# A change to a kernel

A Trainium2 kernel in raw Bass. Each change is traced through the code before it is run; then its result is given, and at the end why.

## The inputs

From the reference program:

~~~python
kernel_name = 'mk_audio_tower_d1_tok_aud1d768_r4_2fd6ad'
~~~

The reference program's inputs, by name, type and shape:

~~~text
x: float32 [64, 4000]
L0_tok_conv_w0: float32 [128, 1, 10]
L0_tok_ln_g0: float32 [128]
L0_tok_ln_b0: float32 [128]
L0_tok_conv_w1: float32 [128, 128, 3]
L0_tok_ln_g1: float32 [128]
L0_tok_ln_b1: float32 [128]
L0_tok_conv_w2: float32 [128, 128, 3]
L0_tok_ln_g2: float32 [128]
L0_tok_ln_b2: float32 [128]
L0_tok_conv_w3: float32 [128, 128, 3]
L0_tok_ln_g3: float32 [128]
L0_tok_ln_b3: float32 [128]
L0_tok_conv_w4: float32 [128, 128, 3]
L0_tok_ln_g4: float32 [128]
L0_tok_ln_b4: float32 [128]
L0_tok_conv_w5: float32 [128, 128, 2]
L0_tok_ln_g5: float32 [128]
L0_tok_ln_b5: float32 [128]
L0_tok_conv_w6: float32 [128, 128, 2]
L0_tok_ln_g6: float32 [128]
L0_tok_ln_b6: float32 [128]
L0_tok_fln_g: float32 [128]
L0_tok_fln_b: float32 [128]
L0_tok_proj_w: float32 [128, 192]
L0_tok_proj_b: float32 [192]
L0_attn_Wq: float32 [192, 192]
L0_attn_bq: float32 [192]
L0_attn_Wk: float32 [192, 192]
L0_attn_bk: float32 [192]
L0_attn_Wv: float32 [192, 192]
L0_attn_bv: float32 [192]
L0_attn_Wo: float32 [192, 192]
L0_attn_bo: float32 [192]
L0_ffn_router_w: float32 [192, 8]
L0_ffn_w_gate: float32 [8, 192, 192]
L0_ffn_w_up: float32 [8, 192, 192]
L0_ffn_w_down: float32 [8, 192, 192]
L0_ffn_ws_gate: float32 [192, 768]
L0_ffn_ws_up: float32 [192, 768]
L0_ffn_ws_down: float32 [768, 192]
L0_ffn_sg_w: float32 [192, 1]
L0_ffn_sg_b: float32 [1]
~~~

## The kernel

This version passes the check below. Parts that the changes do not touch are left out, as marked.

~~~python
from contextlib import ExitStack
from typing import NamedTuple
import concourse.bass as bass
import numpy as np
from concourse import mybir
F32 = mybir.dt.float32
BF16 = mybir.dt.bfloat16
ALU = mybir.AluOpType
ACT = mybir.ActivationFunctionType
AX = mybir.AxisListType
P = 128
CLIPS, SAMPLES, FRAMES = 64, 4000, 12
TAPS0, STRIDE0 = 10, 5
HALF_START = 1920
HALF_SAMPLES = 2005
CHUNK = 20
CHUNK_SAMPLES = STRIDE0 * (CHUNK - 1) + TAPS0
CHUNK_STEP = STRIDE0 * CHUNK
ITERS = 10
RING0, RING1, STEP2 = 40, 20, 10
BATCH_T = 8
TAPS = {1: 3, 2: 3, 3: 3, 4: 3, 5: 2, 6: 2}
TILES = {3: 49, 4: 24, 5: 12, 6: 6}
BLOCK0 = {1: 0, 2: 3, 3: 6, 4: 9, 5: 12, 6: 14}
BLOCKS, EARLY_BLOCKS = 16, 6
EPS = 1e-5
E, HEADS, HD = 192, 12, 16
TOK = CLIPS * FRAMES
TT, NT = 96, 8
FT, NF = 128, 6
HALF = TOK // 2
EXPERTS = 8
HC, ROUTED_HC = 18, 12
SLOTS = [(1, 0, 4, 0), (2, 4, 4, 1), (1, 4, 4, 0), (2, 8, 2, 1),
         (1, 8, 4, 0), (1, 12, 4, 0), (2, 0, 4, 0), (1, 16, 4, 0)]
NS = len(SLOTS)
C1_SLOT = [0, 2, 4, 5, 7]
C2_FIRST, C2_MID, C2_LAST = 6, 1, 3
BANK = [0, 1, 2, 0, 1, 2, 0, 1]
BANK_USED = [2, 2, 5, 3, 3, 3, 3, 3]
BATCH = {0: 1, 2: 2, 3: 3, 5: 4, 6: 5}
FIRST_SLOTS = [s for s in range(NS) if SLOTS[s][3] == 0]
CH_STAGE, CH_TURN, CH_COPY, CH_GRAM, CH_QUAD, CH_SPLIT = (
    {0: 2, 3: 3}, {1: 2, 4: 3}, {2: 2, 5: 3}, {2: 2, 5: 3}, {3: 2, 6: 3}, {4: 2, 7: 3})
SPLIT_STEPS = 5
CONSTS = 5
TOK_CONSTS = 3
ATT_LOADS = 14
QKV_GROUPS = 16
CHUNK_ORDER = list(range(ROUTED_HC, HC)) + list(range(ROUTED_HC))
DOWN_BLOCKS = ROUTED_HC // 3 * 4 + HC - ROUTED_HC
DOWN = [(list(range(ROUTED_HC, HC)), list(range(DOWN_BLOCKS - (HC - ROUTED_HC), DOWN_BLOCKS)), 2 * (HC - ROUTED_HC))]
# ... lines 53 to 55 left out
def ffn_order():
    out, down = [], 0
    for v in range(2 * HC):
        out.append(("hidden", v))
        if down < len(DOWN) and DOWN[down][2] + 1 <= v:
            out.append(("down", down))
            down += 1
    return out + [("down", d) for d in range(down, len(DOWN))]
FFN_ORDER = ffn_order()
def number(i, s):
    if isinstance(i, int) and i == 0:
        return FIRST_SLOTS.index(s)
    return i * NS + (s - (NS - len(FIRST_SLOTS)))
# ... lines 69 to 81 left out
def group(i, s):
    first = isinstance(i, int) and i == 0
    if first and s not in FIRST_SLOTS:
        return None
    layer, t0, tiles, back = SLOTS[s]
    n = number(i, s)
    used = n - BANK_USED[s]
    if first:
        same = [number(0, z) for z in FIRST_SLOTS if z < s and BANK[z] == BANK[s]]
        used = same[-1] if same else None
    par = n % 2 if first else s % 2
    if layer == 1:
        q = t0 // 4
        inputs = [(2 * t - 2) % RING0 for t in range(t0, t0 + 4)]
        if q == 4:
            free = (number(i, C2_FIRST),)
        elif first:
            free = ()
        else:
            free = (number_before(i, C2_FIRST) if q == 0 else number(i, C2_MID if q < 3 else C2_LAST),)
        return Group(n, 1, inputs, RING0, t0, tiles, BANK[s], par, (), used, free, 5 * i + q + 1)
    inputs = [(2 * m - 1) % RING1 for m in range(t0, t0 + tiles)]
    q = (2 * (t0 + tiles - 1) + 1) // 4
    fed = number(i, C1_SLOT[q]) if back == 0 else number_before(i, C1_SLOT[q])
    return Group(n, 2, inputs, RING1, (i - back) * STEP2 + t0, tiles, BANK[s], par, (fed,), used, (), None)
def number_before(i, s):
    if isinstance(i, int):
        return number(i - 1, s)
    return i * NS + (s - (NS - len(FIRST_SLOTS)) - NS)
BEFORE_TAIL = len(FIRST_SLOTS) + NS * (ITERS - 1)
def tail():
# ... lines 113 to 121 left out
    order = []
    while todo:
        best = None
        for k, (layer, t, tiles) in enumerate(todo):
# ... lines 126 to 138 left out
        _, k, need = best
        layer, t, tiles = todo.pop(k)
        n = BEFORE_TAIL + len(order)
        base = STEP2 * (ITERS - 1) if layer == 2 else 0
        if layer == 2:
            inputs = [(2 * m - 1) % RING1 for m in range(t, t + tiles)]
        else:
            inputs = [2 * m + (layer == 3) for m in range(t, t + tiles)]
        order.append(Group(n, layer, inputs, RING1 if layer == 2 else 0, base + t, tiles,
                           (2 + len(order)) % 3, n % 2, (need,), n - 3, (), None))
        for m in range(tiles):
            made[layer, base + t + m] = n
    return order
TAIL = tail()
GROUPS = BEFORE_TAIL + len(TAIL)
def back(i, s, d):
    if isinstance(i, int) and i == 0:
        at = FIRST_SLOTS.index(s) - d
        return group(0, FIRST_SLOTS[at]) if at >= 0 else None
    z = (s - d) % NS
    if z <= s:
        return group(i, z)
    if isinstance(i, int):
        return group(i - 1, z)
    g = group(i, z)
    less = lambda v: None if v is None else v - NS
    return g._replace(n=number_before(i, z), fed=tuple(map(less, g.fed)), bank_free=less(g.bank_free),
                      out_free=tuple(map(less, g.out_free)),
                      out=g.out - STEP2 if g.layer == 2 else g.out)
def audio_tower(nc: bass.Bass, x, conv_w, w0_rows, pick_term, shift, columns, ident, ident_b, proj, proj_b, wq, wk, wv, wo,
                router, gate, up, down, clip_rows, clip_mask, head_rows, rank, out):
    with ExitStack() as ctx:
        def sb(name, shape, dt=F32):
            return ctx.enter_context(nc.sbuf_tensor(name, shape, dt))
        def sem(name):
            return ctx.enter_context(nc.semaphore(name))
# ... lines 175 to 179 left out
        w0 = sb("w0", [P, P])
# ... lines 181 to 185 left out
        w0T = sb("w0T", [P, TAPS0])
        gram = sb("gram", [TAPS0, TAPS0])
        shift_sb = sb("shift_sb", [TAPS0, 2 * CHUNK_STEP])
        gband = sb("gband", [CHUNK_SAMPLES, CHUNK * TAPS0])
        col = sb("col", [P, 16])
        id_f = sb("id_f", [P, P])
        id_b = sb("id_b", [P, P], BF16)
        neg_half, eps = sb("neg_half", [P, CHUNK]), sb("eps", [P, 4])
        stage = sb("stage", [P, 2, CHUNK_SAMPLES])
        stageT = sb("stageT", [CHUNK_SAMPLES, P])
        quad = sb("quad", [P, CHUNK, TAPS0])
        var0 = sb("var0", [P, CHUNK])
        vare0 = sb("vare0", [P, CHUNK])
        rstd0 = sb("rstd0", [P, CHUNK])
# ... lines 200 to 237 left out
        heads_out = sb("heads_out", [TT, E])
        logits = sb("logits", [P, NF, EXPERTS + 1])
        prob, key, first, second, gates = (sb(n, [P, NF, EXPERTS]) for n in ("prob", "key", "first", "second", "gates"))
        small = sb("small", [P, 8, NF])
        silu = sq[:, :, 0:HALF]
        ps = ctx.enter_context(nc.psum_tensor("ps", [P, 8, 512], F32))
        prod = [ps[:, b, :] for b in range(3)]
        turn = ps[:, 3, :]
        c0_ps = ps[:, 4:6, :]
        term_ps = ps[:, 6, :].bitcast(BF16)
        chunk_ps = ps[:, 7, :]
        x_in, w0_in, cw_in, cw2_in, col_in = (sem(n) for n in ("x_in", "w0_in", "cw_in", "cw2_in", "col_in"))
        consts = sem("consts")
        w0_step = sem("w0_step")
        w0_turned, gram_made, gband_made, gband_ready = (
            sem(n) for n in ("w0_turned", "gram_made", "gband_made", "gband_ready"))
        cmean_step, cw_ready = sem("cmean_step"), sem("cw_ready")
        staged, stage_turned, stage_copied, gram_x = (
            sem(n) for n in ("staged", "stage_turned", "stage_copied", "gram_x"))
        quad_made, var0_made, vare0_made, rstd0_made, split_step = (
            sem(n) for n in ("quad_made", "var0_made", "vare0_made", "rstd0_made", "split_step"))
        terms_turned, terms_copied, conv0_done, act0_done = (
            sem(n) for n in ("terms_turned", "terms_copied", "conv0_done", "act0_done"))
# ... lines 261 to 282 left out
        def window(c):
            s = stage[:, c, :]
            return bass.AP(tensor=s.tensor, offset=s.offset, ap=[list(s.ap[0]), [STRIDE0, CHUNK], [1, TAPS0]])
        def tiles(buf, first, n):
            return buf[:, bass.ds(first * P, n * P)] if not isinstance(first, int) else buf[:, first * P:(first + n) * P]
        def wait(eng, s, value):
            if not isinstance(value, int) or value > 0:
                eng.wait_ge(s, value)
        def qkv_copy(g, copy):
            b = (4 + g) % 8
            if g < 12:
                dst, t = (qT if g < 6 else kT), g % 2
                return copy(dst[:, (g % 6) // 2, HALF * t:HALF * t + HALF], ps[:, b, 0:HALF])
            return copy(vext[:, 2 * (g - 12):2 * (g - 12) + 2, :, 0:HD],
                        ps[0:TT, b, 0:2 * E].rearrange("p (a h d) -> p a h d", h=HEADS, d=HD))
        moved = nc.dram_tensor("moved", (TOK, E), F32).ap()
# ... lines 299 to 332 left out
        def _(pe):
            def chunk_turn(c, par):
                pe.wait_ge(staged, c + 1)
                wait(pe, quad_made, c)
                nc.tensor.transpose(chunk_ps[0:CHUNK_SAMPLES, 0:P], stage[:, par, :], id_f[:, :]).then_inc(stage_turned, 1)
            def chunk_gram(c):
                pe.wait_ge(stage_copied, c + 1)
                nc.tensor.matmul(chunk_ps[:, P:P + CHUNK * TAPS0], stageT[:, :], gband[:, :],
                                 start=True, stop=True).then_inc(gram_x, 1)
            def batch_turn(b, m, chunks):
                pe.wait_ge(split_step, SPLIT_STEPS * chunks)
                wait(pe, terms_copied, m)
                t0 = BATCH_T * (b % 5)
                for k in range(BATCH_T // 2):
                    last = nc.tensor.transpose(term_ps[:, P * k:P * k + P],
                                               terms[:, t0 + 2 * k:t0 + 2 * k + 2, :].rearrange("p t k -> p (t k)"), id_b[:, :])
                last.then_inc(terms_turned, 1)
            def batch_multiply(m):
                pe.wait_ge(terms_copied, m + 1)
                wait(pe, act0_done, m)
                nc.tensor.matmul(c0_ps[:, 0, :], w0_stack[0:64, :], termsT[0:64, :], start=True, stop=True)
                nc.tensor.matmul(c0_ps[:, 1, :], w0_stack[64:128, :], termsT[64:128, :],
                                 start=True, stop=True).then_inc(conv0_done, 1)
            def multiply(g):
                if g.batch is not None:
                    pe.wait_ge(act0_done, g.batch)
                for n in g.fed:
                    pe.wait_ge(act_done, n + 1)
                if g.bank_free is not None:
                    pe.wait_ge(norm_done, g.bank_free + 1)
                src, taps = acts[g.layer - 1], TAPS[g.layer]
                for t, first in enumerate(g.inputs):
                    for k in range(taps):
                        at = (first + k) % g.wrap if g.wrap else first + k
                        last = nc.tensor.matmul(prod[g.bank][:, P * t:P * t + P], src[:, P * at:P * at + P],
                                                cw[:, BLOCK0[g.layer] + k, :], start=(k == 0), stop=(k == taps - 1))
                last.then_inc(conv_done, 1)
            def turn_group(g):
                pe.wait_ge(norm_done, g.n + 1)
                wait(pe, act_done, g.n)
                for t in range(g.tiles):
                    last = nc.tensor.transpose(turn[:, P * t:P * t + P], yn[:, g.par, P * t:P * t + P], id_f[:, :])
                last.then_inc(turned, 1)
            def step(i, s, last):
                m = 5 * i + BATCH[s] if s in BATCH and not (last and BATCH[s] == 5) else None
                if m is not None:
                    b = BATCH[s]
                    batch_turn(b, m, 2 * i + (1 if b < 2 else 2 if b < 5 else 3))
                g = group(i, s)
                if g is not None:
                    multiply(g)
                    g2 = back(i, s, 2)
                    if g2 is not None:
                        turn_group(g2)
                if m is not None:
                    batch_multiply(m)
                if not last:
                    if s in CH_TURN:
                        chunk_turn(2 * i + CH_TURN[s], CH_TURN[s] % 2)
                    if s in CH_GRAM:
                        chunk_gram(2 * i + CH_GRAM[s])
            pe.wait_ge(w0_in, 5 * 16)
            pe.wait_ge(w0_step, 3)
            nc.tensor.transpose(chunk_ps[:, 0:TAPS0], w0[0:TAPS0, :], id_f[0:TAPS0, 0:TAPS0]).then_inc(w0_turned, 1)
            pe.wait_ge(gram_made, 1)
            nc.tensor.matmul(chunk_ps[0:TAPS0, 32:32 + TAPS0], w0T[:, :], w0T[:, :], start=True, stop=True).then_inc(w0_turned, 1)
            pe.wait_ge(gram_made, 2)
            for t in range(CHUNK):
                at = CHUNK_STEP - STRIDE0 - STRIDE0 * t
                last = nc.tensor.matmul(chunk_ps[0:CHUNK_SAMPLES, P + TAPS0 * t:P + TAPS0 * t + TAPS0],
                                        shift_sb[:, at:at + CHUNK_SAMPLES], gram[:, :], start=True, stop=True)
            last.then_inc(gband_made, 1)
            pe.wait_ge(gband_ready, 1)
            for c in range(2):
                chunk_turn(c, c)
                chunk_gram(c)
            pe.wait_ge(w0_step, W0_SPLIT)
            batch_turn(0, 0, 1)
            batch_multiply(0)
            pe.wait_ge(consts, CONSTS)
            pe.wait_ge(cw_ready, 1)
            for s in range(NS):
                step(0, s, False)
            with pe.Fori(1, ITERS - 1) as i:
                for s in range(NS):
                    step(i, s, False)
            for s in range(NS):
# ... lines 420 to 454 left out
            def turn_tokens(which):
                for t in range(2):
                    pe.wait_ge(ln_norm, NT * which + 4 * (t + 1))
                    for a in range(4 * t, 4 * t + 4):
                        at = TT * (a % 4)
                        nc.tensor.transpose(ps[:, t, at:at + TT], y[:, a, 0:P], id_f[0:TT, 0:TT])
                        last = nc.tensor.transpose(ps[0:E - P, 2 + t, at:at + TT], y[:, a, P:E], id_f[0:TT, 0:TT])
                    last.then_inc(ln_turned, 1)
# ... lines 463 to 487 left out
            for step_a in range(NT + 3):
                a = step_a
                if a < NT:
                    wait(pe, shifted, a)
                    tok = slice(TT * a, TT * a + TT)
                    for c in range(3):
# ... lines 494 to 498 left out
                if 0 <= a < NT:
                    pe.wait_ge(exp_done, a + 1)
                    wait(pe, att_copied, a)
                    for h in range(HEADS):
                        last = nc.tensor.transpose(ps[0:TT, 4 + h // 4, TT * (h % 4):TT * (h % 4) + TT],
# ... lines 504 to 506 left out
                if 0 <= a < NT:
                    pe.wait_ge(heads_done, a + 1)
                    nc.tensor.transpose(ps[:, 7, 256:256 + TT], heads_out[:, 0:P], id_f[0:TT, 0:TT])
                    nc.tensor.transpose(ps[0:E - P, 7, 256 + TT:256 + 2 * TT], heads_out[:, P:E],
                                        id_f[0:TT, 0:TT]).then_inc(heads_turned, 1)
                a = step_a - 2
                if 0 <= a < NT:
                    pe.wait_ge(att_copied, a + 1)
                    wait(pe, heads_copied, 2 * a)
                    for h in range(HEADS):
                        head = 4 * (h % 3) + h // 3
# ... lines 518 to 538 left out
            def hidden_units(v):
                c, t = CHUNK_ORDER[v // 2], v % 2
                wait(pe, hid_ready, v - 1)
                tok = slice(HALF * t, HALF * t + HALF)
                for k, w in enumerate((wg_sb, wu_sb)):
                    o = ps[:, 2 * (v % 2) + k, 0:HALF]
                    nc.tensor.matmul(o, w[0][:, P * c:P * c + P], yT_a[:, tok], start=True, stop=False)
                    last = nc.tensor.matmul(o, w[1][:, P * c:P * c + P], yT_b[:, tok], start=False, stop=True)
                last.then_inc(hid_done, 1)
            def down_products(d):
                chunks, blocks, need = DOWN[d]
                pe.wait_ge(hid_ready, need)
                for f in range(NF):
                    if f % 2 == 0:
# ... lines 553 to 565 left out
        def _(act):
            def square(g):
                act.wait_ge(conv_done, g.n + 1)
                wait(act, var_done, g.n - 1)
                nc.scalar.activation(sq[:, g.par, 0:g.tiles * P], prod[g.bank][:, 0:g.tiles * P], ACT.Square,
                                     scale=P ** -0.5).then_inc(sq_done, 1)
            def gelu(g):
                act.wait_ge(turned, g.n + 1)
                for n in g.out_free:
                    act.wait_ge(conv_done, n + 1)
                nc.scalar.activation(tiles(acts[g.layer], g.out, g.tiles), turn[:, 0:g.tiles * P], ACT.Gelu,
                                     bias=col[:, 8 + g.layer:9 + g.layer], scale=col[:, g.layer:g.layer + 1]).then_inc(act_done, 1)
            def gelu0(b, m, free):
                act.wait_ge(conv0_done, m + 1)
                if free is not None:
                    act.wait_ge(conv_done, free + 1)
                t0 = BATCH_T * (b % 5)
                ring = early[:, t0 * P:(t0 + BATCH_T) * P].rearrange("p (k two l) -> p two k l", two=2, l=P)
                nc.scalar.activation(ring, c0_ps[:, :, :].rearrange("p two (k l) -> p two k l", l=P), ACT.Gelu,
                                     bias=col[:, 8:9], scale=col[:, 0:1]).then_inc(act0_done, 1)
            def step(i, s, last):
                g = group(i, s)
                if g is not None and (g1 := back(i, s, 1)) is not None:
                    square(g1)
                z = s - 1
                if z in BATCH and not (last and BATCH[z] == 5):
                    b = BATCH[z]
                    if b == 5:
                        free = number(i, C1_SLOT[1])
                    elif b == 4:
                        free = number(i, C1_SLOT[0])
                    else:
                        free = None if isinstance(i, int) and i == 0 else number_before(i, C1_SLOT[b + 1])
                    gelu0(b, 5 * i + b, free)
                if g is not None and (g3 := back(i, s, 3)) is not None:
                    gelu(g3)
# ... lines 602 to 636 left out
            def copy_tokens(which):
                for t in range(2):
                    act.wait_ge(ln_turned, 2 * which + t + 1)
                    nc.scalar.activation(yT_a[:, HALF * t:HALF * t + HALF], ps[:, t, 0:HALF], ACT.Copy).then_inc(yTa_ready, 1)
# ... lines 641 to 644 left out
            for step_a in range(NT + 3):
# ... lines 646 to 656 left out
                if 0 <= a < NT:
                    act.wait_ge(att_turned, a + 1)
                    wait(act, values_done, a)
                    nc.scalar.activation(attT[:, :, :].rearrange("p (b h) k -> p b (h k)", b=3), ps[0:TT, 4:7, 0:4 * TT],
                                         ACT.Copy).then_inc(att_copied, 1)
# ... lines 662 to 665 left out
            for v in range(2 * HC):
                act.wait_ge(hid_done, v + 1)
                wait(act, hid_ready, v - 1)
                nc.scalar.activation(silu[:, v % 2, :], ps[:, 2 * (v % 2), 0:HALF], ACT.Silu).then_inc(silu_done, 1)
        @block.gpsimd
        def _(pool):
            def stage_chunk(c, par):
                wait(pool, split_step, SPLIT_STEPS * (c - 2) + 1)
                pool.tensor_copy(stage[:, par, :], x_sb[:, bass.ds(c * CHUNK_STEP, CHUNK_SAMPLES)]
                                 if not isinstance(c, int) else x_sb[:, c * CHUNK_STEP:c * CHUNK_STEP + CHUNK_SAMPLES]).then_inc(staged, 1)
            def rstd_chunk(c):
                pool.wait_ge(vare0_made, c + 1)
                wait(pool, split_step, SPLIT_STEPS * (c - 1) + 1)
                pool.tensor_tensor(rstd0[:, :], vare0[:, :], neg_half[:, :], ALU.pow).then_inc(rstd0_made, 1)
            def rstd_group(g):
                pool.wait_ge(var_done, g.n + 1)
                t = g.tiles
                pool.tensor_tensor(vare[:, g.par, 0:t], var[:, g.par, 0:t], eps[:, 0:t], ALU.add).then_inc(rstd_step, 1)
                pool.wait_ge(rstd_step, g.n + 1)
                wait(pool, norm_done, g.n - 1)
                pool.tensor_tensor(rstd[:, g.par, 0:t], vare[:, g.par, 0:t], neg_half[:, 0:t], ALU.pow).then_inc(rstd_done, 1)
            def step(i, s, last):
                if group(i, s) is not None and (g1 := back(i, s, 1)) is not None:
                    rstd_group(g1)
                if not last:
                    if s in CH_STAGE:
                        stage_chunk(2 * i + CH_STAGE[s], CH_STAGE[s] % 2)
                    if s in CH_QUAD:
                        rstd_chunk(2 * i + CH_QUAD[s])
            pool.memset(neg_half[:, :], -0.5).then_inc(consts, 1)
            pool.memset(eps[:, :], EPS).then_inc(consts, 1)
            pool.memset(terms[:, :, :], 0.0).then_inc(consts, 1)
            pool.memset(early[:, (RING0 - 2) * P:RING0 * P], 0.0).then_inc(consts, 1)
            pool.memset(x1[:, (RING1 - 1) * P:RING1 * P], 0.0).then_inc(consts, 1)
            pool.wait_ge(x_in, 32)
            pool.wait_ge(consts, CONSTS)
            stage_chunk(0, 0)
            stage_chunk(1, 1)
            rstd_chunk(0)
            rstd_chunk(1)
            for s in range(NS):
                step(0, s, False)
            with pool.Fori(1, ITERS - 1) as i:
                for s in range(NS):
                    step(i, s, False)
            for s in range(NS):
                step(ITERS - 1, s, True)
            for g in [group(ITERS - 1, NS - 1)] + TAIL:
                rstd_group(g)
            pool.wait_ge(act_done, GROUPS)
            pool.memset(ones[:, :], 1.0).then_inc(tok_consts, 1)
            pool.memset(yT_b[64:65, :], 1.0).then_inc(tok_consts, 1)
            pool.wait_ge(tok_consts, 2)
            pool.memset(vext, 1.0).then_inc(tok_consts, 1)
            def rstd_tokens(k, sem_in, at, rows, n):
                pool.wait_ge(sem_in, at)
                pool.tensor_scalar(vtok[0:rows, 0:n], mv[0:rows, 0:n, 1], 1.0, EPS, ALU.mult, ALU.add).then_inc(tok_var, 1)
                pool.wait_ge(tok_var, k + 1)
                pool.tensor_tensor(rtok[0:rows, 0:n], vtok[0:rows, 0:n], neg_half[0:rows, 0:n], ALU.pow).then_inc(tok_rstd, 1)
            rstd_tokens(0, fln_stats, 2, P, 6)
            rstd_tokens(1, ln_stats, 2, TT, NT)
            rstd_tokens(2, ln_stats, 4, TT, NT)
        @block.vector
        def _(dve):
            def copy_terms(m):
                dve.wait_ge(terms_turned, m + 1)
                wait(dve, conv0_done, m)
                nc.vector.tensor_copy(termsT[:, :], term_ps[:, 0:512]).then_inc(terms_copied, 1)
            def copy_stage(c):
                dve.wait_ge(stage_turned, c + 1)
                wait(dve, gram_x, c)
                nc.vector.tensor_copy(stageT[:, :], chunk_ps[0:CHUNK_SAMPLES, 0:P]).then_inc(stage_copied, 1)
            def quad_chunk(c, par):
                dve.wait_ge(gram_x, c + 1)
                wait(dve, vare0_made, c)
                nc.vector.tensor_tensor(quad[:, :, :], chunk_ps[:, P:P + CHUNK * TAPS0].rearrange("p (t k) -> p t k", k=TAPS0),
                                        window(par), ALU.mult).then_inc(quad_made, 1)
                dve.wait_ge(quad_made, c + 1)
                nc.vector.tensor_reduce(var0[:, :], quad[:, :, :], AX.X, ALU.add).then_inc(var0_made, 1)
                dve.wait_ge(var0_made, c + 1)
                wait(dve, rstd0_made, c)
                nc.vector.tensor_scalar(vare0[:, :], var0[:, :], 0.0, EPS, ALU.max, ALU.add).then_inc(vare0_made, 1)
            def split_chunk(c, par, used):
                dve.wait_ge(rstd0_made, c + 1)
                k = SPLIT_STEPS * c
                wait(dve, split_step, k)
                nc.vector.tensor_tensor(xs[:, :, :], window(par), rstd0[:, :].unsqueeze(2).to_broadcast([P, CHUNK, TAPS0]),
                                        ALU.mult).then_inc(split_step, 1)
                dve.wait_ge(split_step, k + 1)
                if used is not None:
                    dve.wait_ge(terms_turned, used)
                t = terms[:, CHUNK * par:CHUNK * par + CHUNK, :]
                def section(a, n):
                    return t[:, :, TAPS0 * a:TAPS0 * (a + n)].rearrange("p t (s k) -> p t s k", k=TAPS0)
                def again(v, n):
                    return v[:, :, :].unsqueeze(2).to_broadcast([P, CHUNK, n, TAPS0])
                nc.vector.tensor_copy(section(0, 3), again(xs, 3)).then_inc(split_step, 1)
                dve.wait_ge(split_step, k + 2)
                nc.vector.tensor_tensor(xrest[:, :, :], xs[:, :, :], t[:, :, 0:TAPS0], ALU.subtract).then_inc(split_step, 1)
                dve.wait_ge(split_step, k + 3)
                nc.vector.tensor_copy(section(3, 2), again(xrest, 2)).then_inc(split_step, 1)
                dve.wait_ge(split_step, k + 4)
                nc.vector.tensor_tensor(t[:, :, 5 * TAPS0:6 * TAPS0], xrest[:, :, :], t[:, :, 3 * TAPS0:4 * TAPS0],
                                        ALU.subtract).then_inc(split_step, 1)
            def sum_group(g):
                dve.wait_ge(sq_done, g.n + 1)
                wait(dve, rstd_step, g.n - 1)
                nc.vector.tensor_reduce(var[:, g.par, 0:g.tiles], sq[:, g.par, 0:g.tiles * P].rearrange("p (t c) -> p t c", c=P),
                                        AX.X, ALU.add).then_inc(var_done, 1)
            def norm_group(g):
                dve.wait_ge(rstd_done, g.n + 1)
                wait(dve, turned, g.n - 1)
                t = g.tiles
                nc.vector.tensor_tensor(yn[:, g.par, 0:t * P].rearrange("p (t c) -> p t c", c=P),
                                        prod[g.bank][:, 0:t * P].rearrange("p (t c) -> p t c", c=P),
                                        rstd[:, g.par, 0:t].unsqueeze(2).to_broadcast([P, t, P]), ALU.mult).then_inc(norm_done, 1)
            def step(i, s, last):
                if s in BATCH and not (last and BATCH[s] == 5):
                    copy_terms(5 * i + BATCH[s])
                g = group(i, s)
                g1 = back(i, s, 1) if g is not None else None
                if g1 is not None:
                    sum_group(g1)
                if not last:
                    if s in CH_COPY:
                        copy_stage(2 * i + CH_COPY[s])
                    if s in CH_QUAD:
                        quad_chunk(2 * i + CH_QUAD[s], CH_QUAD[s] % 2)
                if g1 is not None:
                    norm_group(g1)
                if not last and s in CH_SPLIT:
                    c = CH_SPLIT[s]
                    split_chunk(2 * i + c, c % 2, 5 * i + (3 if c == 2 else 5))
            dve.wait_ge(w0_in, 5 * 16)
            done = [0]
            def w0_next(ins):
                done[0] += 1
                ins.then_inc(w0_step, 1)
                dve.wait_ge(w0_step, done[0])
            w0_next(nc.vector.tensor_reduce(w0mean[:, :], w0[:, :], AX.X, ALU.add))
            w0_next(nc.vector.tensor_scalar(w0mean[:, :], w0mean[:, :], -1.0 / P, None, ALU.mult))
            w0_next(nc.vector.tensor_scalar(w0[:, :], w0[:, :], w0mean[:, 0:1], None, ALU.add))
            dve.wait_ge(w0_turned, 1)
            nc.vector.tensor_copy(w0T[:, :], chunk_ps[:, 0:TAPS0]).then_inc(gram_made, 1)
            dve.wait_ge(w0_turned, 2)
            nc.vector.tensor_scalar(gram[:, :], chunk_ps[0:TAPS0, 32:32 + TAPS0], 1.0 / P, None, ALU.mult).then_inc(gram_made, 1)
            dve.wait_ge(gband_made, 1)
            nc.vector.tensor_copy(gband[:, :], chunk_ps[0:CHUNK_SAMPLES, P:P + CHUNK * TAPS0]).then_inc(gband_ready, 1)
            w0_next(nc.vector.tensor_copy(w0term[:, 0, :], w0[:, :]))
            w0_next(nc.vector.tensor_tensor(w0rest[:, :], w0[:, :], w0term[:, 0, :], ALU.subtract))
            w0_next(nc.vector.tensor_copy(w0term[:, 1, :], w0rest[:, :]))
            w0_next(nc.vector.tensor_tensor(w0term[:, 2, :], w0rest[:, :], w0term[:, 1, :], ALU.subtract))
            w0_next(nc.vector.tensor_scalar(w0_stack[:, :], w0term[:, 0, :], pick_sb[:, 0:1], None, ALU.mult))
            for k in (1, 2):
                w0_next(nc.vector.scalar_tensor_tensor(w0_stack[:, :], w0term[:, k, :], pick_sb[:, k:k + 1], w0_stack[:, :],
                                                       ALU.mult, ALU.add))
            assert done[0] == W0_SPLIT
            copy_stage(0)
            quad_chunk(0, 0)
            copy_stage(1)
            quad_chunk(1, 1)
            dve.wait_ge(consts, CONSTS)
            split_chunk(0, 0, None)
            split_chunk(1, 1, None)
            copy_terms(0)
            def centre(a, b, base):
                nc.vector.tensor_reduce(cmean[:, a:b], cw[:, a:b, :], AX.X, ALU.add).then_inc(cmean_step, 1)
                dve.wait_ge(cmean_step, base + 1)
                nc.vector.tensor_scalar(cmean[:, a:b], cmean[:, a:b], -1.0 / P, None, ALU.mult).then_inc(cmean_step, 1)
                dve.wait_ge(cmean_step, base + 2)
                for k in range(a, b):
                    last = nc.vector.tensor_scalar(cw[:, k, :], cw[:, k, :], cmean[:, k:k + 1], None, ALU.add)
                last.then_inc(cw_ready, 1)
# ... lines 839 to 843 left out
            centre(EARLY_BLOCKS, BLOCKS, 2)
            with dve.Fori(1, ITERS - 1) as i:
                for s in range(NS):
                    step(i, s, False)
            for s in range(NS):
                step(ITERS - 1, s, True)
            for g in [group(ITERS - 1, NS - 1)] + TAIL:
                sum_group(g)
                norm_group(g)
            for j in range(6):
                if j in (0, 4):
                    dve.wait_ge(fln_turned, 1 + j // 4)
                last = nc.vector.bn_stats(stat[:, j, :], ps[:, j // 4, P * (j % 4):P * (j % 4) + P])
            last.then_inc(fln_stats, 1)
            dve.wait_ge(fln_stats, 1)
# ... lines 859 to 867 left out
            def norm_tokens(which, h, ready):
# ... lines 869 to 878 left out
                for a in range(NT):
                    nc.vector.tensor_scalar(y[:, a, :], h[:, a, :], mv[0:TT, a, 0:1], rtok[0:TT, a:a + 1],
                                            ALU.subtract, ALU.mult).then_inc(ln_norm, 1)
                for t in range(2):
                    dve.wait_ge(ln_turned, 2 * which + t + 1)
# ... lines 884 to 889 left out
            for step_a in range(NT + 2):
                a = step_a
                if a < NT:
                    dve.wait_ge(scores_done, a + 1)
                    s4 = ps[0:TT, 0:4, 0:3 * TT].rearrange("p r (c k) -> p r c k", k=TT)
                    t4 = top[:, :].rearrange("p (r c) -> p r c", c=3)
                    wait(dve, shifted, a)
                    nc.vector.tensor_reduce(t4, s4, AX.X, ALU.max).then_inc(top_done, 1)
                    dve.wait_ge(top_done, a + 1)
                    wait(dve, att_turned, a - 1)
                    nc.vector.tensor_tensor(att[:, a % 2, :, :].rearrange("p (r c) k -> p r c k", c=3), s4,
                                            t4.unsqueeze(3).to_broadcast([TT, 4, 3, TT]), ALU.subtract).then_inc(shifted, 1)
                a = step_a - 2
                if 0 <= a < NT:
                    dve.wait_ge(values_done, a + 1)
                    o = ps[0:TT, 7, 0:HEADS * (HD + 1)].rearrange("p (h d) -> p h d", d=HD + 1)
                    wait(dve, heads_done, a)
                    nc.vector.reciprocal(rsum[:, :], o[:, :, HD]).then_inc(rsum_done, 1)
                    dve.wait_ge(rsum_done, a + 1)
                    wait(dve, heads_turned, a)
                    nc.vector.tensor_tensor(heads_out[:, :].rearrange("p (c r d) -> p r c d", r=4, d=HD),
                                            o[:, :, 0:HD].rearrange("p (r c) d -> p r c d", c=3),
                                            rsum[:, :].rearrange("p (r c) -> p r c", c=3).unsqueeze(3).to_broadcast([TT, 4, 3, HD]),
                                            ALU.mult).then_inc(heads_done, 1)
            for k in range(NT // 2):
                dve.wait_ge(out_done, k + 1)
# ... lines 916 to 919 left out
            def router_next(ins):
                steps[0] += 1
                ins.then_inc(router_step, 1)
                dve.wait_ge(router_step, steps[0])
            def wide(v):
                return v.unsqueeze(2).to_broadcast([P, NF, EXPERTS])
# ... lines 926 to 949 left out
            def gate_units(v):
                c, t = CHUNK_ORDER[v // 2], v % 2
                dve.wait_ge(silu_done, v + 1)
                nc.vector.tensor_tensor(hidden[:, c, HALF * t:HALF * t + HALF], ps[:, 2 * (v % 2) + 1, 0:HALF], silu[:, v % 2, :],
                                        ALU.mult).then_inc(hid_ready, 1)
            def add_down(d):
                for f in range(NF):
                    if f % 2 == 0:
                        dve.wait_ge(down_done, NF // 2 * d + f // 2 + 1)
                    if d == 0:
                        dve.wait_ge(h2_moved, 32)
                        weight = small[:, 1, f:f + 1]
                    else:
                        dve.wait_ge(acc_done, NF * (d - 1) + f + 1)
                        weight = gates[:, f, d - 1:d]
                    nc.vector.scalar_tensor_tensor(acc[:, f, :], ps[:, 4 + f // 2, E * (f % 2):E * (f % 2) + E], weight, acc[:, f, :],
                                                   ALU.mult, ALU.add).then_inc(acc_done, 1)
            for kind, k in FFN_ORDER:
                (gate_units if kind == "hidden" else add_down)(k)
def layout(a):
    f, b16 = np.float32, mybir.dt.np(BF16)
    w0 = a["L0_tok_conv_w0"][:, 0, :].T
# ... lines 972 to 980 left out
    def with_bias(w, bias):
        return np.concatenate([w, bias[None, :]])
    def by_head(w):
        out = np.zeros((w.shape[0], HEADS, 32), f)
        out[:, :, 0:HD] = w.reshape(w.shape[0], HEADS, HD)
        return out.reshape(w.shape[0], HEADS * 32)
    def beside(w, shared):
        w = np.concatenate([w.transpose(1, 0, 2).reshape(E, EXPERTS * E), shared], axis=1)
        return np.concatenate([w, np.zeros((1, w.shape[1]), f)])
# ... lines 990 to 1000 left out
    same = clip[None, :] == np.arange(8)[:, None]
# ... lines 1002 to 1004 left out
    return {
# ... lines 1006 to 1021 left out
        "rank": np.tile(np.arange(EXPERTS, 0, -1, dtype=f), (P, NF)),
    }
def kernel(**inputs):
    import concourse.bacc as bacc
    from concourse.bass_utils import run_bass_kernel_spmd as run
    arrays = {k: np.ascontiguousarray(v) for k, v in layout({k: np.asarray(v) for k, v in inputs.items()}).items()}
    nc = bacc.Bacc("TRN2", target_bir_lowering=False, num_devices=1)
    ins = {k: nc.dram_tensor(f"in_{k}", v.shape, mybir.dt.from_np(v.dtype), kind="ExternalInput").ap()
           for k, v in arrays.items()}
    out = nc.dram_tensor("out", (TOK, E), F32, kind="ExternalOutput").ap()
    audio_tower(nc, **ins, out=out)
    r = run(nc, [{f"in_{k}": v for k, v in arrays.items()}], core_ids=[0])
    return r.results[0]["out"].reshape(CLIPS, FRAMES, E)
~~~

## The check

Each version is built for the chip and then run in the instruction-level simulator with its race detector on. The run must end, and the outputs must be finite and agree with the reference within bounds. A version can fail by a data race, a semaphore race, a deadlock, NaN or inf, wrong values, a read of memory that it has not written, or a refusal by the build. The simulator fills memory that was never written with NaN and refuses most reads of bytes that still belong to an earlier tile.

## Change 1, to the kernel above

~~~diff
--- before.py
+++ after.py
@@ -36,12 +36,11 @@
 NS = len(SLOTS)
 C1_SLOT = [0, 2, 4, 5, 7]
 C2_FIRST, C2_MID, C2_LAST = 6, 1, 3
-BANK = [0, 1, 2, 0, 1, 2, 0, 1]
-BANK_USED = [2, 2, 5, 3, 3, 3, 3, 3]
+BANKS = 4
 BATCH = {0: 1, 2: 2, 3: 3, 5: 4, 6: 5}
 FIRST_SLOTS = [s for s in range(NS) if SLOTS[s][3] == 0]
-CH_STAGE, CH_TURN, CH_COPY, CH_GRAM, CH_QUAD, CH_SPLIT = (
-    {0: 2, 3: 3}, {1: 2, 4: 3}, {2: 2, 5: 3}, {2: 2, 5: 3}, {3: 2, 6: 3}, {4: 2, 7: 3})
+CH_STAGE, CH_GRAM, CH_QUAD, CH_SPLIT = {0: 2, 3: 3}, {1: 2, 4: 3}, {2: 2, 5: 3}, {4: 2, 7: 3}
+CH_RSTD = {2: (2, 0), 3: (2, 1), 5: (3, 0), 6: (3, 1)}
 SPLIT_STEPS = 5
 CONSTS = 5
 TOK_CONSTS = 3
@@ -85,11 +84,10 @@
         return None
     layer, t0, tiles, back = SLOTS[s]
     n = number(i, s)
-    used = n - BANK_USED[s]
+    used = n - BANKS
     if first:
-        same = [number(0, z) for z in FIRST_SLOTS if z < s and BANK[z] == BANK[s]]
-        used = same[-1] if same else None
-    par = n % 2 if first else s % 2
+        used = n - BANKS if n >= BANKS else None
+    par, bank = (s + len(FIRST_SLOTS)) % 2, (s + len(FIRST_SLOTS)) % BANKS
     if layer == 1:
         q = t0 // 4
         inputs = [(2 * t - 2) % RING0 for t in range(t0, t0 + 4)]
@@ -99,11 +97,11 @@
             free = ()
         else:
             free = (number_before(i, C2_FIRST) if q == 0 else number(i, C2_MID if q < 3 else C2_LAST),)
-        return Group(n, 1, inputs, RING0, t0, tiles, BANK[s], par, (), used, free, 5 * i + q + 1)
+        return Group(n, 1, inputs, RING0, t0, tiles, bank, par, (), used, free, 5 * i + q + 1)
     inputs = [(2 * m - 1) % RING1 for m in range(t0, t0 + tiles)]
     q = (2 * (t0 + tiles - 1) + 1) // 4
     fed = number(i, C1_SLOT[q]) if back == 0 else number_before(i, C1_SLOT[q])
-    return Group(n, 2, inputs, RING1, (i - back) * STEP2 + t0, tiles, BANK[s], par, (fed,), used, (), None)
+    return Group(n, 2, inputs, RING1, (i - back) * STEP2 + t0, tiles, bank, par, (fed,), used, (), None)
 def number_before(i, s):
     if isinstance(i, int):
         return number(i - 1, s)
@@ -145,7 +143,7 @@
         else:
             inputs = [2 * m + (layer == 3) for m in range(t, t + tiles)]
         order.append(Group(n, layer, inputs, RING1 if layer == 2 else 0, base + t, tiles,
-                           (2 + len(order)) % 3, n % 2, (need,), n - 3, (), None))
+                           n % BANKS, n % 2, (need,), n - BANKS, (), None))
         for m in range(tiles):
             made[layer, base + t + m] = n
     return order
@@ -241,11 +239,12 @@
         small = sb("small", [P, 8, NF])
         silu = sq[:, :, 0:HALF]
         ps = ctx.enter_context(nc.psum_tensor("ps", [P, 8, 512], F32))
-        prod = [ps[:, b, :] for b in range(3)]
-        turn = ps[:, 3, :]
-        c0_ps = ps[:, 4:6, :]
-        term_ps = ps[:, 6, :].bitcast(BF16)
-        chunk_ps = ps[:, 7, :]
+        prod = [ps[:, b, :] for b in range(BANKS)]
+        turn = ps[:, 4, :]
+        c0_ps = ps[:, 5:7, :]
+        chunk_ps = ps[:, 7, 0:CHUNK * TAPS0]
+        term_ps = ps[:, 7, :].bitcast(BF16)[:, 512:]
+        setup_ps = ps[:, 7, :]
         x_in, w0_in, cw_in, cw2_in, col_in = (sem(n) for n in ("x_in", "w0_in", "cw_in", "cw2_in", "col_in"))
         consts = sem("consts")
         w0_step = sem("w0_step")
@@ -337,7 +336,7 @@
                 nc.tensor.transpose(chunk_ps[0:CHUNK_SAMPLES, 0:P], stage[:, par, :], id_f[:, :]).then_inc(stage_turned, 1)
             def chunk_gram(c):
                 pe.wait_ge(stage_copied, c + 1)
-                nc.tensor.matmul(chunk_ps[:, P:P + CHUNK * TAPS0], stageT[:, :], gband[:, :],
+                nc.tensor.matmul(chunk_ps[:, :], stageT[:, :], gband[:, :],
                                  start=True, stop=True).then_inc(gram_x, 1)
             def batch_turn(b, m, chunks):
                 pe.wait_ge(split_step, SPLIT_STEPS * chunks)
@@ -387,19 +386,19 @@
                 if m is not None:
                     batch_multiply(m)
                 if not last:
-                    if s in CH_TURN:
-                        chunk_turn(2 * i + CH_TURN[s], CH_TURN[s] % 2)
+                    if s in CH_STAGE:
+                        chunk_turn(2 * i + CH_STAGE[s], CH_STAGE[s] % 2)
                     if s in CH_GRAM:
                         chunk_gram(2 * i + CH_GRAM[s])
             pe.wait_ge(w0_in, 5 * 16)
             pe.wait_ge(w0_step, 3)
-            nc.tensor.transpose(chunk_ps[:, 0:TAPS0], w0[0:TAPS0, :], id_f[0:TAPS0, 0:TAPS0]).then_inc(w0_turned, 1)
+            nc.tensor.transpose(setup_ps[:, 0:TAPS0], w0[0:TAPS0, :], id_f[0:TAPS0, 0:TAPS0]).then_inc(w0_turned, 1)
             pe.wait_ge(gram_made, 1)
-            nc.tensor.matmul(chunk_ps[0:TAPS0, 32:32 + TAPS0], w0T[:, :], w0T[:, :], start=True, stop=True).then_inc(w0_turned, 1)
+            nc.tensor.matmul(setup_ps[0:TAPS0, 32:32 + TAPS0], w0T[:, :], w0T[:, :], start=True, stop=True).then_inc(w0_turned, 1)
             pe.wait_ge(gram_made, 2)
             for t in range(CHUNK):
                 at = CHUNK_STEP - STRIDE0 - STRIDE0 * t
-                last = nc.tensor.matmul(chunk_ps[0:CHUNK_SAMPLES, P + TAPS0 * t:P + TAPS0 * t + TAPS0],
+                last = nc.tensor.matmul(setup_ps[0:CHUNK_SAMPLES, P + TAPS0 * t:P + TAPS0 * t + TAPS0],
                                         shift_sb[:, at:at + CHUNK_SAMPLES], gram[:, :], start=True, stop=True)
             last.then_inc(gband_made, 1)
             pe.wait_ge(gband_ready, 1)
@@ -673,10 +672,11 @@
                 wait(pool, split_step, SPLIT_STEPS * (c - 2) + 1)
                 pool.tensor_copy(stage[:, par, :], x_sb[:, bass.ds(c * CHUNK_STEP, CHUNK_SAMPLES)]
                                  if not isinstance(c, int) else x_sb[:, c * CHUNK_STEP:c * CHUNK_STEP + CHUNK_SAMPLES]).then_inc(staged, 1)
-            def rstd_chunk(c):
+            def rstd_chunk(c, half):
                 pool.wait_ge(vare0_made, c + 1)
                 wait(pool, split_step, SPLIT_STEPS * (c - 1) + 1)
-                pool.tensor_tensor(rstd0[:, :], vare0[:, :], neg_half[:, :], ALU.pow).then_inc(rstd0_made, 1)
+                v = slice(CHUNK // 2 * half, CHUNK // 2 * (half + 1))
+                pool.tensor_tensor(rstd0[:, v], vare0[:, v], neg_half[:, v], ALU.pow).then_inc(rstd0_made, 1)
             def rstd_group(g):
                 pool.wait_ge(var_done, g.n + 1)
                 t = g.tiles
@@ -690,8 +690,8 @@
                 if not last:
                     if s in CH_STAGE:
                         stage_chunk(2 * i + CH_STAGE[s], CH_STAGE[s] % 2)
-                    if s in CH_QUAD:
-                        rstd_chunk(2 * i + CH_QUAD[s])
+                    if s in CH_RSTD:
+                        rstd_chunk(2 * i + CH_RSTD[s][0], CH_RSTD[s][1])
             pool.memset(neg_half[:, :], -0.5).then_inc(consts, 1)
             pool.memset(eps[:, :], EPS).then_inc(consts, 1)
             pool.memset(terms[:, :, :], 0.0).then_inc(consts, 1)
@@ -701,8 +701,9 @@
             pool.wait_ge(consts, CONSTS)
             stage_chunk(0, 0)
             stage_chunk(1, 1)
-            rstd_chunk(0)
-            rstd_chunk(1)
+            for c in range(2):
+                for half in range(2):
+                    rstd_chunk(c, half)
             for s in range(NS):
                 step(0, s, False)
             with pool.Fori(1, ITERS - 1) as i:
@@ -738,15 +739,15 @@
             def quad_chunk(c, par):
                 dve.wait_ge(gram_x, c + 1)
                 wait(dve, vare0_made, c)
-                nc.vector.tensor_tensor(quad[:, :, :], chunk_ps[:, P:P + CHUNK * TAPS0].rearrange("p (t k) -> p t k", k=TAPS0),
+                nc.vector.tensor_tensor(quad[:, :, :], chunk_ps[:, :].rearrange("p (t k) -> p t k", k=TAPS0),
                                         window(par), ALU.mult).then_inc(quad_made, 1)
                 dve.wait_ge(quad_made, c + 1)
                 nc.vector.tensor_reduce(var0[:, :], quad[:, :, :], AX.X, ALU.add).then_inc(var0_made, 1)
                 dve.wait_ge(var0_made, c + 1)
-                wait(dve, rstd0_made, c)
+                wait(dve, rstd0_made, 2 * c)
                 nc.vector.tensor_scalar(vare0[:, :], var0[:, :], 0.0, EPS, ALU.max, ALU.add).then_inc(vare0_made, 1)
             def split_chunk(c, par, used):
-                dve.wait_ge(rstd0_made, c + 1)
+                dve.wait_ge(rstd0_made, 2 * c + 2)
                 k = SPLIT_STEPS * c
                 wait(dve, split_step, k)
                 nc.vector.tensor_tensor(xs[:, :, :], window(par), rstd0[:, :].unsqueeze(2).to_broadcast([P, CHUNK, TAPS0]),
@@ -780,22 +781,21 @@
                                         prod[g.bank][:, 0:t * P].rearrange("p (t c) -> p t c", c=P),
                                         rstd[:, g.par, 0:t].unsqueeze(2).to_broadcast([P, t, P]), ALU.mult).then_inc(norm_done, 1)
             def step(i, s, last):
+                g = group(i, s)
+                if g is not None and (g2 := back(i, s, 2)) is not None:
+                    norm_group(g2)
                 if s in BATCH and not (last and BATCH[s] == 5):
                     copy_terms(5 * i + BATCH[s])
-                g = group(i, s)
-                g1 = back(i, s, 1) if g is not None else None
-                if g1 is not None:
+                if g is not None and (g1 := back(i, s, 1)) is not None:
                     sum_group(g1)
                 if not last:
-                    if s in CH_COPY:
-                        copy_stage(2 * i + CH_COPY[s])
+                    if s in CH_GRAM:
+                        copy_stage(2 * i + CH_GRAM[s])
                     if s in CH_QUAD:
                         quad_chunk(2 * i + CH_QUAD[s], CH_QUAD[s] % 2)
-                if g1 is not None:
-                    norm_group(g1)
-                if not last and s in CH_SPLIT:
-                    c = CH_SPLIT[s]
-                    split_chunk(2 * i + c, c % 2, 5 * i + (3 if c == 2 else 5))
+                    if s in CH_SPLIT:
+                        c = CH_SPLIT[s]
+                        split_chunk(2 * i + c, c % 2, 5 * i + (3 if c == 2 else 5))
             dve.wait_ge(w0_in, 5 * 16)
             done = [0]
             def w0_next(ins):
@@ -806,11 +806,11 @@
             w0_next(nc.vector.tensor_scalar(w0mean[:, :], w0mean[:, :], -1.0 / P, None, ALU.mult))
             w0_next(nc.vector.tensor_scalar(w0[:, :], w0[:, :], w0mean[:, 0:1], None, ALU.add))
             dve.wait_ge(w0_turned, 1)
-            nc.vector.tensor_copy(w0T[:, :], chunk_ps[:, 0:TAPS0]).then_inc(gram_made, 1)
+            nc.vector.tensor_copy(w0T[:, :], setup_ps[:, 0:TAPS0]).then_inc(gram_made, 1)
             dve.wait_ge(w0_turned, 2)
-            nc.vector.tensor_scalar(gram[:, :], chunk_ps[0:TAPS0, 32:32 + TAPS0], 1.0 / P, None, ALU.mult).then_inc(gram_made, 1)
+            nc.vector.tensor_scalar(gram[:, :], setup_ps[0:TAPS0, 32:32 + TAPS0], 1.0 / P, None, ALU.mult).then_inc(gram_made, 1)
             dve.wait_ge(gband_made, 1)
-            nc.vector.tensor_copy(gband[:, :], chunk_ps[0:CHUNK_SAMPLES, P:P + CHUNK * TAPS0]).then_inc(gband_ready, 1)
+            nc.vector.tensor_copy(gband[:, :], setup_ps[0:CHUNK_SAMPLES, P:P + CHUNK * TAPS0]).then_inc(gband_ready, 1)
             w0_next(nc.vector.tensor_copy(w0term[:, 0, :], w0[:, :]))
             w0_next(nc.vector.tensor_tensor(w0rest[:, :], w0[:, :], w0term[:, 0, :], ALU.subtract))
             w0_next(nc.vector.tensor_copy(w0term[:, 1, :], w0rest[:, :]))
@@ -847,9 +847,15 @@
                     step(i, s, False)
             for s in range(NS):
                 step(ITERS - 1, s, True)
-            for g in [group(ITERS - 1, NS - 1)] + TAIL:
-                sum_group(g)
-                norm_group(g)
+            every = [group(ITERS - 1, NS - 2), group(ITERS - 1, NS - 1)] + TAIL
+            normed = 0
+            for k, g in enumerate(every):
+                after = max(every[k + 1].fed) if 1 <= k + 1 < len(every) and every[k + 1].fed else 0
+                if k > 0:
+                    sum_group(g)
+                while normed <= k and (normed < k or after >= g.n - 2 or g is every[-1]):
+                    norm_group(every[normed])
+                    normed += 1
             for j in range(6):
                 if j in (0, 4):
                     dve.wait_ge(fln_turned, 1 + j // 4)
~~~

### Trace

1. The diff, in order.
- Constants: `BANK` and `BANK_USED` give way to `BANKS = 4`. `CH_TURN` and `CH_COPY` go. Chunk turn is at s=0,3, gram and copy at 1,4, quad at 2,5. `CH_RSTD` splits the pow into two halves.
- `group`: `used = n - BANKS`; for the first trip `n - BANKS if n >= BANKS else None`. `par` and `bank` are `(s + len(FIRST_SLOTS))` modulo 2 and 4 on every trip.
- `tail`: bank `n % BANKS`, bank_free `n - BANKS`.
- PSUM: prod in banks 0-3, turn in 4, c0_ps in 5-6. In bank 7, chunk_ps takes bytes 0-799 and term_ps bytes 1024-2047. setup_ps is bank 7 whole.
- PE: gram writes chunk_ps columns 0-199; turn and gram move; setup uses setup_ps.
- Pool: `rstd_chunk(c, half)`, two increments of rstd0_made per chunk.
- DVE: waits `2 * c` and `2 * c + 2` on rstd0_made; `norm_group` delayed to two groups back; the tail loop is rewritten.

2. Slot numbers. `FIRST_SLOTS` holds the slots with back 0: 0, 2, 4, 5, 6, 7, so its length is 6. On trip 0 these have n = 0..5. Later, n = 8i + s - 2. For trip 1: s=0 is n=6, s=1 is n=7, s=7 is n=13. For i >= 1, (s+6)%4 equals n%4, and (s+6)%2 equals n%2. A steady group therefore shares its bank with n-4, which matches `used`.

3. The seam between trips 0 and 1. Trip 0 banks by (s+6)%4: n=0 bank 2, n=1 bank 0, n=2 bank 2, n=3 bank 3, n=4 bank 0, n=5 bank 1. n=6 takes bank 2 with used=2 (bank 2). n=7 takes bank 3 with used=3. n=8 takes bank 0 with used=4. n=9 takes bank 1 with used=5. The seam is right.

4. Inside trip 0: is each reuse covered? n=0 (s=0) and n=2 (s=4) both take bank 2. For n=2, `used = n - BANKS if n >= BANKS else None` gives None, so `multiply` skips `pe.wait_ge(norm_done, g.bank_free + 1)`. Likewise n=4 (s=6) reuses bank 0 of n=1 but has used=0, so it waits for norm_done >= 1, one short of group 1.

5. Can another wait save bank 2? PE at s=4: `multiply` of n=2 waits act0_done >= 3 (batch 5*0+2+1), fed is empty, then it writes bank 2. Only afterwards does `turn_group(back(0,4,2))`, group 0, wait for norm_done >= 1. DVE runs `norm_group` of group 0 at its step s=4, reading `prod[2]`. PE has already waited by then for terms_copied >= 4 (from batch_multiply(3) at s=3), and, in chunk_turn(3), for staged >= 4 and quad_made >= 3. All of those DVE events precede norm group 0 in DVE order, since `step` at s=4 starts with that norm. gelu0(2), behind act0_done 3, depends on conv0_done 3 and not on any norm. Nothing orders the PE write after the DVE read of bank 2. If PE is first, group 0 is normalised from group 2's products.

6. Parity on trip 0. The old line took `n % 2 if first`. Now n=0, 1, 2 (s=0, 2, 4) all have par 0. `square` of n=1 waits `conv_done` >= 2 and `wait(act, var_done, 0)`, which emits nothing. It writes sq[:, 0]. DVE `sum_group` of n=0 reads sq[:, 0] at its step 2, after copy_terms(2). Does ACT have a path from that read? At its step 3 ACT ran gelu0(2), which needs conv0_done 3. That rests on terms_copied 3, i.e. copy_terms(2), issued before sum_group(0) on DVE. gelu0(3) comes after square(1) in ACT's step 4. So no path exists: write and read of sq[:, 0] are unordered. The same alternating-slot assumption is broken for var, vare, rstd and yn. For instance, `sum_group` of n=1 waits `rstd_step` >= 0, i.e. nothing, before writing var[:, 0]. At DVE s=4, though, norm group 0 has waited for rstd_done 1, which follows the vare add, so var itself is closed there by `dve.wait_ge(rstd_done, g.n + 1)`.

7. Bank 7 is now shared by two streams. Trip 0, s=2: DVE runs copy_terms(2), sum_group(0), then quad_chunk(2), which reads chunk_ps. PE after batch_multiply(2) goes to s=3 and runs batch_turn(3), with waits split_step >= 10 and terms_copied >= 3. copy_terms(2) meets the second, and the first belongs to chunks 0 and 1. The wait on quad_made >= 3 sits in chunk_turn(3), later in the same PE step. So the transposes into bytes 1024-2047 of bank 7 can run while DVE reads bytes 0-799. The Trainium skill's page "PSUM — Partial Sum Buffer" states that two engines on one bank and quadrant collide even at disjoint columns. A middle trip repeats it with 5i+3, and s=5 against s=6 does too: batch_turn(5) waits split_step 5(2i+3) and terms_copied 5i+5, neither set after quad_chunk(2i+3).

8. Does the bank sharing hurt elsewhere? batch_turn(1) at s=0 waits terms_copied 1, and DVE has finished quad_chunk(1) before copy_terms(0): closed. chunk_turn(2) waits quad_made 2 and follows batch_multiply(1), which waited for terms_copied 2: closed. chunk_gram(2) overwrites the columns copy_stage read, but `pe.wait_ge(stage_copied, c + 1)` closes that. In setup, batch_turn(0) waits split_step 5, after both prologue quads.

9. The has_written bits. Transposes clear bank 7's bits, but gram is one `start=True` matmul with nothing accumulated after it. Closed.

10. Do rstd halves count right? Chunk c gives 2c+1 and 2c+2. split waits `2 * c + 2`, and vare0 of chunk c waits `2 * c`, so both halves of c-1 have read it. Pool halves for chunk 2 are at s=2 and 3, before split at s=4; for chunk 3 they are at s=5 and 6, before split at s=7. Each half waits split_step 5(c-1)+1, so the previous xs read of rstd0 is done. Closed.

11. Could it hang before the race counts? Trip 1, s=0: n=6 waits norm_done 3; DVE norms n=2 at step 6 of trip 0, which needs only steps up to 5. PE turn of g2 at s needs the norm at the head of the same DVE step, which needs Pool's rstd from step s-1. copy_terms needs batch_turn, the head of the PE step. Fed slots lie four back (s=1 from the previous slot 5, s=6 from slot 2), and from trip 1 on gelu comes three steps later. No cycle shows.

12. Tail: `every` starts with slots 6 and 7; Pool's loop starts at 7, having done 6 in step 7. At k=1, slot 7 is summed and then slot 6 normed, and numbering stays in order. `tail` and PE's tail turns are partly left out, so this is not judged further.

13. Operand legality: `bitcast(BF16)[:, 512:]` gives 512 columns, just what `term_ps[:, 0:512]` reads, written whole by four transposes of 128. quad reads one PSUM input. Widths stay inside one bank. DVE reading bf16 in PSUM is allowed.

14. Weighing: the forecast is a data race. The earliest unordered pairs are the ACT write of sq[:, 0] by square(1) against sum_group(0), and the bank 7 transposes against quad_chunk(2). PE's unguarded reuse of bank 2 by group 2 against norm_group(0) follows. All three lie in trip 0 and none has a semaphore path. Wrong values might follow from the bank 2 reuse, but the race detector should speak first.

Verdict before the run: it fails with a data race (chance of passing: 3 in 100).

### Result

The version failed with a data race.

~~~text
PsumBankConflict: PSUM bank conflict (core 0): PE WRITE(ps) and the earlier DVE READ(ps) both use PSUM bank 7, partitions 0-31, and nothing orders them: the earlier instruction is DVE instruction #45 and engine PE is only synchronized with DVE instructions through #43.
Prior Instruction I-3171 : DVE TensorTensor wait:S[vare0_made]>=2 out=[dt.float32@quad_set:[[200, 128], [1, 200]]] in=[dt.float32@ps_set+3584:[[4096, 128], [1, 200]], dt.float32@stage_set:[[210, 128], [5, 20], [1, 10]]] op=AluOpType.mult  update:S[quad_made]++1
Current Instruction I-197 :  PE Matmult wait:S[terms_copied]>=3 out=[dt.bfloat16@ps_set+7680:[[8192, 128], [1, 128]]] in=[dt.bfloat16@id_b_set:[[128, 128], [1, 128]], dt.bfloat16@terms_set+1536:[[2560, 128], [1, 128]]] start_tensor_calc=True stop_tensor_calc=True is_transpose=True tile_size=(128, 128) tile_position=(0, 0) 
~~~

## Trying a fix

Step 7 found it: PE's bank 7 transposes, `terms_copied` >= 3, against DVE's `quad_chunk(2)`, which updates `quad_made`. PE must wait for that quad at slots 3 and 6, except on the last trip. Steps 4 to 6 need first-trip banks and parity by `n`.

~~~diff
--- before.py
+++ after.py
@@ -88,5 +88,6 @@
     if first:
         used = n - BANKS if n >= BANKS else None
-    par, bank = (s + len(FIRST_SLOTS)) % 2, (s + len(FIRST_SLOTS)) % BANKS
+    turn_at = n if first else s + len(FIRST_SLOTS)
+    par, bank = turn_at % 2, turn_at % BANKS
     if layer == 1:
         q = t0 // 4
@@ -377,4 +378,6 @@
                 if m is not None:
                     b = BATCH[s]
+                    if not last and s - 1 in CH_QUAD:
+                        pe.wait_ge(quad_made, 2 * i + CH_QUAD[s - 1] + 1)
                     batch_turn(b, m, 2 * i + (1 if b < 2 else 2 if b < 5 else 3))
                 g = group(i, s)
~~~

The waits ask for quads that DVE issues one slot earlier, so they close both bank 7 pairs without a cycle; the last trip makes no quad and adds no wait. Trip 0 takes banks 0, 1, 2, 3, 0, 1 and alternating parity, which meets bank 2 of group 6 and matches `used`. The remaining risk is the tail: DVE's delayed norms must suit PE turns in lines left out. Chance of passing: 82 in 100.

The patched version passed the check.

The run confirms that no race, hang or wrong value remains in the check; it was not run on a chip. The patch cures the fault: the wait really orders PE's transposes after `quad_chunk`'s read, and the overlap of the two is given up, while the four product banks and the earlier chunk turns stay. The new lines for `par` and `bank` passed together with the wait, and no run tested them alone. The remark on PE's tail turns rests on left-out lines.

## Why change 1 failed

The rule that decides it comes from the message and from the Trainium skill's page "PSUM — Partial Sum Buffer": accesses by two engines to one bank and quadrant need an order even at disjoint columns. In the original kernel `term_ps` sat in bank 6 and `chunk_ps` in bank 7, so none was needed here. By that page a chip would be harmed too when the accesses overlap: error 1004 and mostly wrong data for the reader.

The trace in hindsight. The forecast was right. Step 7 decided it and names the exact pair of the message. The first run settles only that pair. The bank 2 reuse of steps 4 and 5 and the `sq` parity of step 6 follow from the printed lines, but no run reported them; the patched version mends them and passed, which does not show that they would have failed alone. Step 4 is wrong to put group 4's reuse of bank 0 beside the bank 2 gap: its own wait is one short, but PE's `turn_group` of group 1 at slot 5 has already waited for `norm_done` >= 2, so only bank 2 is open. Step 12 left part of the tail open because lines are left out; the patched version passed with that tail unchanged.

To carry over. When two PSUM buffers are packed into one bank to free another, list every engine's reads and writes of that bank and check that waits order any two accesses by different engines to the same quadrant, even where the columns are disjoint.
